# A change to a kernel

A Trainium2 kernel in Tile. Each change is traced through the code before it is run; then its result is given, and at the end why.

## The inputs

The reference program's inputs, by name, type and shape:

~~~text
x: float32 [64, 128, 512]
fside_16xSxS_0: float32 [16, 128, 128]
cond_64: float32 [64, 64]
mask_BxS_bk0: bool [64, 128]
mask_BxS_bf1: bool [64, 128]
L0_cond_g_in: float32 [512]
L0_cond_null_attn_bias: float32 [16]
L0_cond_Wq: float32 [512, 1024]
L0_cond_Wkv: float32 [512, 128]
L0_cond_Wo: float32 [1024, 512]
L0_cond_g_out: float32 [512]
L1_cond_g_norm: float32 [512]
L1_cond_Wq: float32 [512, 1024]
L1_cond_Wkv: float32 [512, 128]
L1_cond_q_scale: float32 [64]
L1_cond_k_scale: float32 [64]
L1_cond_null_attn_bias: float32 [16]
L1_cond_w0: float32 [1, 512]
L1_cond_b0: float32 [512]
L1_cond_g0: float32 [512]
L1_cond_w1: float32 [512, 512]
L1_cond_b1: float32 [512]
L1_cond_g1: float32 [512]
L1_cond_w2: float32 [512, 16]
L1_cond_b2: float32 [16]
L1_cond_Wout: float32 [1024, 512]
L1_cond_g_out: float32 [512]
~~~

## The kernel

This version passes the check below.

~~~python
from contextlib import ExitStack
import concourse.bass as bass
import concourse.tile as tile
from concourse import mybir
from concourse.masks import make_identity
from concourse._compat import with_exitstack
F32 = mybir.dt.float32
F32R = mybir.dt.float32r
I32 = mybir.dt.int32
U8 = mybir.dt.uint8
AF = mybir.ActivationFunctionType
ALU = mybir.AluOpType
AX = mybir.AxisListType
PSUM = bass.MemoryType.PSUM
P = 128
S = 128
DIM = 512
H = 16
DH = 64
NC = DIM // P
NP = H // 2
NQ = H * DH
LC, KC, VC = 0, H, H + 7 * DH
BANKS = ((0, H + 7 * DH), (VC, 7 * DH), (VC + 7 * DH, 4 * DH))
WC = H + 18 * DH
QHEADS = ((0, 6), (6, 12), (12, 16))
NV = H - 2
NVW = NV + 96
MB = 2
EPS = 1e-5
NEG = -1e38
NORM2_MIN = 1e-24
ENGINES = {
    mybir.EngineType.PE,
    mybir.EngineType.DVE,
    mybir.EngineType.Activation,
    mybir.EngineType.Pool,
}
@with_exitstack
def tile_two_attention_layers(ctx: ExitStack, tc: tile.TileContext, a, out: bass.AP):
    nc = tc.nc
    x = a["x"]
    B = x.shape[0]
    def pool(name, bufs, **kw):
        return ctx.enter_context(tc.tile_pool(name=name, bufs=bufs, **kw))
    const = pool("const", 1)
    def cons(shape, name, dt=F32):
        return const.tile(shape, dt, tag=name, name=name)
    wts = pool("wts", 1)
    stg = pool("stg", 2)
    p1 = pool("p1", 1)
    p2 = pool("p2", 2)
    p4 = pool("p4", 4)
    ps_sim = pool("ps_sim", 2, space=PSUM)
    ps_tr = pool("ps_tr", 3, space=PSUM)
    ps_q = pool("ps_q", 2, space=PSUM)
    ps_y = pool("ps_y", 1, space=PSUM)
    pdr = pool("dram", 1, space=bass.MemoryType.DRAM)
    mid = pdr.tile([B, S, DIM], F32, tag="mid", name="mid")
    bias1 = pdr.tile([P, H, S], F32, tag="bias1", name="bias1")
    ident = cons([P, P], "ident")
    neghalf = cons([P, 7], "neghalf")
    NB = 2
    kbh = [cons([P, 2, S], f"kbh{i}", F32R) for i in range(NB)]
    kbl = [cons([P, 2, S], f"kbl{i}", F32R) for i in range(NB)]
    a3s = [cons([P, 3, 32], f"a3{i}") for i in range(NB)]
    nk = cons([P, DH], "nk")
    keys = [cons([P, DH], f"nk{L}") for L in range(2)]
    nvcol = cons([P, 1], "nvcol")
    nvst = [cons([P, NVW], f"nvst{i}", F32R) for i in range(2)]
    ks2 = cons([P, DH], "ks2")
    names = (
        ("L0_cond_g_in", "L0_cond_Wq", "L0_cond_Wkv", "L0_cond_Wo", "L0_cond_g_out",
         "L0_cond_null_attn_bias"),
        ("L1_cond_g_norm", "L1_cond_Wq", "L1_cond_Wkv", "L1_cond_Wout", "L1_cond_g_out",
         "L1_cond_null_attn_bias"),
    )
    masks = (a["mask_BxS_bk0"], a["mask_BxS_bf1"])
    def pow_neghalf(t, n):
        nc.gpsimd.tensor_tensor(t, t, neghalf[:, 0:n], ALU.pow)
    def ln_stats(src, root=True):
        st = p4.tile([P, 6], F32, tag="st", name="st")
        nc.vector.bn_stats(st, src)
        mv = p4.tile([P, 2], F32, tag="mv", name="mv")
        nc.vector.bn_aggr(mv, st)
        rs = p4.tile([P, 1], F32, tag="rs", name="rs")
        if root:
            ln_root((mv, rs))
        return mv, rs
    def ln_root(stats):
        mv, rs = stats
        nc.gpsimd.tensor_scalar_add(rs, mv[:, 1:2], EPS)
        pow_neghalf(rs, 1)
    def split_lo(lo, src, hi):
        nc.vector.tensor_tensor(lo, src, hi.bitcast(F32), ALU.subtract)
    def null_values():
        for st in nvst:
            nc.gpsimd.memset(st.bitcast(F32), 0.0)
        for t in range(2):
            half = slice(t * DH, (t + 1) * DH)
            hi, lo = (st[half, NV + t : NV + t + 65 : 32] for st in nvst)
            col = nvcol[half, :].to_broadcast([DH, 3])
            nc.vector.tensor_copy(hi, col)
            split_lo(lo, col, hi)
    def prep_layer(L, w, raws):
        g_in, Wq, Wkv, _, _, nb = (a[n] for n in names[L])
        def first():
            w["gin"] = p1.tile([P, NC], F32, tag=f"gin{L}", name="gin")
            with nc.allow_non_contiguous_dma(reason="512 gains, once"):
                nc.scalar.dma_start(out=w["gin"], in_=g_in.rearrange("(c p) -> p c", p=P))
            w["nbias"] = p1.tile([P, H], F32, tag=f"nbias{L}", name="nbias")
            nc.scalar.dma_start(out=w["nbias"], in_=nb.partition_broadcast(P))
            w["wh"] = wts.tile([P, NC, WC], F32R, tag=f"wh{L}", name="wh")
            w["wl"] = wts.tile([P, NC, WC], F32R, tag=f"wl{L}", name="wl")
        def load(c):
            cs = slice(c * P, (c + 1) * P)
            raw = w["raw", c] = raws(c)
            n1 = QHEADS[0][1] * DH
            nc.sync.dma_start(out=raw[:, KC + DH : VC], in_=Wq[cs, 0:n1])
            nc.sync.dma_start(out=raw[:, VC + DH : WC], in_=Wq[cs, n1:])
            for n0, k0 in ((KC, 0), (VC, DH)):
                nc.sync.dma_start(out=raw[:, n0 : n0 + DH], in_=Wkv[cs, k0 : k0 + DH])
        def products(c):
            raw = w["raw", c]
            tag = "work" if L else ("work", "oh", "ol", "qh")[c]
            prod = w["prod", c] = p1.tile([P, H, DH], F32, tag=tag, name="prod")
            for h0, n0, nh in ((0, KC + DH, 6), (6, VC + DH, 10)):
                nc.gpsimd.tensor_tensor(
                    prod[:, h0 : h0 + nh, :],
                    raw[:, n0 : n0 + nh * DH].rearrange("p (h d) -> p h d", h=nh),
                    keys[L][:, None, :].to_broadcast([P, nh, DH]),
                    ALU.mult,
                )
        def null(c):
            nc.vector.tensor_reduce(
                w["raw", c][:, LC:KC], w["prod", c], AX.X, ALU.add
            )
        def high(c):
            nc.scalar.activation(
                w["wh"][:, c, :], w["raw", c], AF.Copy, scale=w["gin"][:, c : c + 1]
            )
        def low(c):
            nc.vector.scalar_tensor_tensor(
                w["wl"][:, c, :], w["raw", c], w["gin"][:, c : c + 1],
                w["wh"][:, c, :].bitcast(F32), ALU.mult, ALU.subtract,
            )
        return first, load, products, null, high, low
    def prep_out(L, w, raws):
        Wo = a[names[L][3]].rearrange("(c p) m -> p c m", p=P)
        tags = ("woh", "wol") if L == 0 else ("wh0", "wl0")
        def first():
            w["woh"] = wts.tile([P, NP, DIM], F32R, tag=tags[0], name="woh")
            w["wol"] = wts.tile([P, NP, DIM], F32R, tag=tags[1], name="wol")
        def load(m):
            w["rawo", m] = raws(m)
            nc.sync.dma_start(out=w["rawo", m], in_=Wo[:, 2 * m : 2 * m + 2, :])
        def split(hp):
            raw = w["rawo", hp // 2][:, hp % 2, :]
            nc.scalar.copy(w["woh"][:, hp, :], raw)
            split_lo(w["wol"][:, hp, :], raw, w["woh"][:, hp, :])
        def null_out():
            steps = []
            def mm(k, st, rhs, hp):
                if k == 0:
                    w["pn"] = ps_y.tile([96, DIM], F32, tag="y", name="pn")
                nc.tensor.matmul(
                    w["pn"], st[:, NV - 2 * hp : NV - 2 * hp + 96], rhs[:, hp, :],
                    start=(k == 0), stop=(k == 3 * NP - 1),
                )
            hi, lo = nvst
            k = 0
            for st, rhs in ((hi, w["woh"]), (hi, w["wol"]), (lo, w["woh"])):
                for hp in range(NP):
                    steps.append((mm, k, st, rhs, hp))
                    k += 1
            return steps
        def last():
            w["gout"] = p1.tile([P, DIM], F32, tag="gout", name="gout")
            nc.sync.dma_start(out=w["gout"], in_=a[names[L][4]].partition_broadcast(P))
            w["nw"] = p1.tile([96, DIM], F32R, tag="nw", name="nw")
            nc.scalar.copy(w["nw"], w["pn"])
            split_lo(w["nw"][64:96, :], w["pn"][64:96, :], w["nw"][64:96, :])
        return first, load, split, null_out, last
    def causal(bias, m):
        nc.gpsimd.affine_select(
            out=bias, in_=bias, compare_op=ALU.is_ge, fill=NEG, base=0,
            pattern=[[0, m], [-1, S]], channel_multiplier=1,
        )
    def prep_bias1():
        d = {}
        def rows():
            big = wts.tile([P, 5, DIM], F32, tag="wh1", name="rows")
            for n, name in enumerate(("w0", "b0", "g0", "b1", "g1")):
                src = a[f"L1_cond_{name}"]
                if len(src.shape) == 2:
                    src = src[0]
                d[name] = big[:, n, :]
                nc.scalar.dma_start(out=d[name], in_=src.partition_broadcast(P))
            d["w1"] = wts.tile([P, NC, DIM], F32, tag="wl1", name="w1")
            nc.sync.dma_start(
                out=d["w1"], in_=a["L1_cond_w1"].rearrange("(c p) m -> p c m", p=P)
            )
            d["w2"] = cons([P, NC, H], "w2")
            nc.scalar.dma_start(
                out=d["w2"], in_=a["L1_cond_w2"].rearrange("(c p) m -> p c m", p=P)
            )
            d["b2"] = cons([H, 1], "b2")
            nc.scalar.dma_start(out=d["b2"], in_=a["L1_cond_b2"][:, None])
            ksc = cons([P, DH], "ksc")
            nc.scalar.dma_start(out=ksc, in_=a["L1_cond_k_scale"].partition_broadcast(P))
            nc.scalar.dma_start(out=ks2, in_=a["L1_cond_q_scale"].partition_broadcast(P))
            d["ksc"] = ksc
            for n in range(2):
                d["hT", n] = stg.tile([P, NC, 2 * P], F32, tag="stage", name="hT")
        def null_key():
            nn = cons([P, 1], "nn")
            nc.vector.scalar_tensor_tensor(ks2, ks2, 8.0, d["ksc"], ALU.mult, ALU.mult)
            nc.vector.tensor_tensor(keys[1], nk, nk, ALU.mult)
            nc.vector.tensor_reduce(nn, keys[1], AX.X, ALU.add)
            nc.gpsimd.tensor_scalar_max(nn, nn, NORM2_MIN)
            pow_neghalf(nn, 1)
            nc.vector.scalar_tensor_tensor(keys[1], nk, nn, ks2, ALU.mult, ALU.mult)
        def first(t):
            d["h", t] = p1.tile([P, 2, DIM], F32, tag="work", name="h0")
            h = d["h", t][:, 0, :]
            posi = p4.tile([P, 1], I32, tag="posi", name="posi")
            nc.gpsimd.iota(posi, [[0, 1]], base=S - 1 - t * P, channel_multiplier=-1)
            pos = p4.tile([P, 1], F32, tag="pos", name="pos")
            nc.vector.tensor_copy(pos, posi)
            nc.vector.scalar_tensor_tensor(h, d["w0"], pos, d["b0"], ALU.mult, ALU.add)
            d["stats", t] = ln_stats(h)
        def second(t):
            ps = d["ps"] = ps_q.tile([P, DIM], F32, tag="q", name="ps_h1")
            for c in range(NC):
                nc.tensor.matmul(
                    ps, d["hT", 0][:, c, t * P : (t + 1) * P], d["w1"][:, c, :],
                    start=(c == 0), stop=(c == NC - 1),
                )
            d["h", t] = p1.tile([P, 2, DIM], F32, tag="work", name="h1")
            h = d["h", t][:, 0, :]
            nc.vector.tensor_tensor(h, ps, d["b1"], ALU.add)
            d["stats", t] = ln_stats(h)
        def half(n, t):
            mv, rs = d["stats", t]
            h = d["h", t][:, 0, :]
            nc.vector.scalar_tensor_tensor(
                h, h, mv[:, 0:1], d[f"g{n}"], ALU.subtract, ALU.mult
            )
            nc.vector.tensor_scalar(h, h, rs, 0.5, ALU.mult, ALU.mult)
            nc.scalar.activation(d["h", t][:, 1, :], h, AF.Tanh)
        def silu(n, t):
            h, th = (d["h", t][:, k, :] for k in range(2))
            nc.vector.scalar_tensor_tensor(h, th, 1.0, h, ALU.add, ALU.mult)
        def turn(n, t):
            ps = ps_tr.tile([P, NC, P], F32, tag="tr", name="ps_hT")
            for c in range(NC):
                nc.tensor.transpose(ps[:, c, :], d["h", t][:, 0, c * P : (c + 1) * P], ident)
            nc.vector.tensor_copy(d["hT", n][:, :, t * P : (t + 1) * P], ps)
        def table():
            pst = ps_q.tile([H, 2 * P], F32, tag="q", name="ps_table")
            for c in range(NC):
                nc.tensor.matmul(
                    pst, d["w2"][:, c, :], d["hT", 1][:, c, :],
                    start=(c == 0), stop=(c == NC - 1),
                )
            work = p1.tile([P, 2, DIM], F32, tag="work", name="table")
            tb = work[0:H, 0, 0 : 2 * P]
            nc.vector.tensor_scalar_add(tb, pst, d["b2"])
            scratch = pdr.tile([H, 2 * P], F32, tag="scratch", name="scratch")
            nc.sync.dma_start(out=scratch, in_=tb)
            d["flipped"] = wts.tile([P, H, S], F32, tag="wh1", name="flipped")
            nc.sync.dma_start(
                out=d["flipped"],
                in_=bass.AP(scratch.tensor, scratch.offset, [[1, P], [2 * P, H], [1, S]]),
            )
            rev = d["rev"] = work[:, 1, 0:P]
            nc.gpsimd.memset(rev, 0.0)
            nc.gpsimd.affine_select(
                out=rev, in_=rev, compare_op=ALU.not_equal, fill=1.0, base=-(P - 1),
                pattern=[[1, P]], channel_multiplier=1,
            )
            d["bias"] = wts.tile([P, H, S], F32, tag="wl1", name="bias1")
        def reverse(m):
            ms = slice(4 * m, 4 * m + 4)
            ps = ps_tr.tile([P, 4, S], F32, tag="tr", name="ps_rev")
            nc.tensor.matmul(ps, d["rev"], d["flipped"][:, ms, :], start=True, stop=True)
            nc.vector.tensor_copy(d["bias"][:, ms, :], ps)
            causal(d["bias"][:, ms, :], 4)
            nc.sync.dma_start(out=bias1[:, ms, :], in_=d["bias"][:, ms, :])
        steps = [(rows,), (null_key,)]
        for n, f in enumerate((first, second)):
            for t in range(2):
                steps += [(f, t), (half, n, t), (silu, n, t), (turn, n, t)]
        return steps + [(table,)] + [(reverse, m) for m in range(4)]
    madds = {}
    def mask_row(L, b):
        g = b // MB
        if (L, g) not in madds:
            mu8 = p2.tile([P, MB, S], U8, tag="mu8", name="mu8")
            nc.sync.dma_start(
                out=mu8.rearrange("p b s -> p (b s)"),
                in_=masks[L].rearrange("b s -> (b s)")[MB * g * S : MB * (g + 1) * S]
                .partition_broadcast(P),
            )
            madd = p2.tile([P, MB, S], F32, tag="madd", name="madd")
            nc.gpsimd.tensor_scalar(madd, mu8, -NEG, NEG, ALU.mult, ALU.add)
            madds[L, g] = madd
        return madds[L, g][:, b % MB, :]
    class Batch:
        def __init__(self, L, b, t):
            self.L, self.b, self.t = L, b, t
            self.pT = {}
            self.src = (x if L == 0 else mid)[b]
        def load(self):
            self.x = p2.tile([P, DIM], F32, tag="x", name="x")
            nc.sync.dma_start(out=self.x, in_=self.src)
        def reload(self):
            self.xr = p2.tile([P, DIM], F32, tag="xr", name="xr")
            nc.sync.dma_start(out=self.xr, in_=self.src)
        def stats(self):
            self.st = ln_stats(self.x, root=False)
        def root(self):
            ln_root(self.st)
        def norm(self):
            mv, rs = self.st
            nc.vector.tensor_scalar(
                self.x, self.x, mv[:, 0:1], rs, ALU.subtract, ALU.mult
            )
        def norm_T(self):
            pt = ps_tr.tile([P, NC, P], F32, tag="tr", name="pt_x")
            for c in range(NC):
                nc.tensor.transpose(pt[:, c, :], self.x[:, c * P : (c + 1) * P], ident)
            self.xh = p1.tile([P, NC, P], F32R, tag="xh", name="xh")
            self.xl = p1.tile([P, NC, P], F32R, tag="xl", name="xl")
            nc.scalar.copy(self.xh, pt)
            split_lo(self.xl, pt, self.xh)
        def project(self, w):
            self.w = w
            self.q = p1.tile([P, NQ], F32, tag="q", name="q")
            self.pss, self.rn = [], []
            self.nln = p2.tile([P, H], F32, tag="nln", name="nln")
            steps = []
            def mm(n, k, lhs, rhs, c):
                n0, nn = BANKS[n]
                if k == 0:
                    ps, tag = (ps_sim, "sim") if self.t == 0 and n == 2 else (ps_q, "q")
                    self.pss.append(ps.tile([P, nn], F32, tag=tag, name="pq"))
                nc.tensor.matmul(
                    self.pss[n], lhs[:, c, :], rhs[:, c, n0 : n0 + nn],
                    start=(k == 0), stop=(k == 3 * NC - 1),
                )
                if k == 3 * NC - 1:
                    self.take(n)
            passes = ((self.xh, w["wh"]), (self.xh, w["wl"]), (self.xl, w["wh"]))
            for n in range(3):
                for c in range(NC):
                    for k, (lhs, rhs) in enumerate(passes):
                        steps.append((mm, n, 3 * c + k, lhs, rhs, c))
            if self.t == 0:
                steps.sort(key=lambda step: step[5])
            return steps
        def take(self, n):
            ps = self.pss[n]
            nn = BANKS[n][1]
            h0, h1 = QHEADS[n]
            nh = h1 - h0
            e = nn - nh * DH
            if n == 1:
                self.v = p2.tile([P, DH], F32, tag="v", name="v")
                nc.scalar.copy(self.v, ps[:, 0:DH])
            if n == 0:
                self.kd = p1.tile([P, 2, DH], F32, tag="kd", name="kd")
            if self.L == 0:
                nc.scalar.copy(self.q[:, h0 * DH : h1 * DH], ps[:, e:nn])
                if n == 0:
                    nc.vector.tensor_scalar_mul(
                        self.kd, ps[:, None, KC:e].to_broadcast([P, 2, DH]), DH**-0.5
                    )
                    nc.vector.scalar_tensor_tensor(
                        self.nln, ps[:, LC:KC], -1.0, self.w["nbias"],
                        ALU.mult, ALU.subtract,
                    )
                return
            if n == 0:
                e = KC
            m = (nn - e) // DH
            sq = p2.tile([P, 7 * DH], F32, tag="sq", name="sq")
            nc.scalar.activation(sq[:, 0 : m * DH], ps[:, e:nn], AF.Square)
            rn = p4.tile([P, 7], F32, tag="rn", name="rn")
            self.rn.append(rn)
            nc.vector.tensor_reduce(
                rn[:, 0:m], sq[:, 0 : m * DH].rearrange("p (h d) -> p h d", d=DH),
                AX.X, ALU.add,
            )
            nc.gpsimd.tensor_scalar_max(rn[:, 0:m], rn[:, 0:m], NORM2_MIN)
            pow_neghalf(rn[:, 0:m], m)
        def scale(self, n):
            if self.L == 0:
                return
            ps, rn = self.pss[n], self.rn[n]
            h0, h1 = QHEADS[n]
            nh = h1 - h0
            e = BANKS[n][1] - nh * DH
            g = 1 if n == 0 else 0
            if n == 0:
                nc.vector.scalar_tensor_tensor(
                    self.kd, ps[:, None, KC:e].to_broadcast([P, 2, DH]), rn[:, 0:1],
                    ks2[:, None, :].to_broadcast([P, 2, DH]), ALU.mult, ALU.mult,
                )
                nc.vector.tensor_scalar_mul(self.nln, ps[:, LC:KC], -1.0)
            nc.vector.tensor_tensor(
                self.q[:, h0 * DH : h1 * DH].rearrange("p (h d) -> p h d", d=DH),
                ps[:, e : e + nh * DH].rearrange("p (h d) -> p h d", d=DH),
                rn[:, g : g + nh, None].to_broadcast([P, nh, DH]),
                ALU.mult,
            )
            nln = self.nln[:, h0:h1]
            nc.vector.tensor_tensor(nln, nln, rn[:, g : g + nh], ALU.mult)
            nc.vector.tensor_tensor(nln, nln, self.w["nbias"][:, h0:h1], ALU.subtract)
        def key_T(self):
            self.kh, self.kl = kbh[self.t % NB], kbl[self.t % NB]
            pk = ps_tr.tile([P, P], F32, tag="tr", name="pt_k")
            nc.tensor.transpose(pk, self.kd.rearrange("p t d -> p (t d)"), ident)
            for t in range(2):
                half = slice(t * DH, (t + 1) * DH)
                nc.scalar.copy(self.kh[half, t, :], pk[half, :])
            for t in range(2):
                half = slice(t * DH, (t + 1) * DH)
                split_lo(self.kl[half, t, :], pk[half, :], self.kh[half, t, :])
        def query_T(self, m):
            if m == 0:
                self.qh = p1.tile([P, NP, P], F32R, tag="qh", name="qh")
                self.ql = p1.tile([P, NP, P], F32R, tag="ql", name="ql")
            pb, pe = QHEADS[m][0] // 2, QHEADS[m][1] // 2
            pt = ps_tr.tile([P, 3, P], F32, tag="tr", name="pt_q")
            for k in range(pe - pb):
                hp = pb + k
                nc.tensor.transpose(pt[:, k, :], self.q[:, hp * P : (hp + 1) * P], ident)
            qh = self.qh[:, pb:pe, :]
            nc.scalar.copy(qh, pt[:, 0 : pe - pb, :])
            split_lo(self.ql[:, pb:pe, :], pt[:, 0 : pe - pb, :], qh)
        def mask(self):
            self.mrow = mask_row(self.L, self.b)
        def bias_mask(self, m):
            if m == 0:
                self.bm = [None] * 4
            self.bm[m] = p1.tile([P, 4, S], F32, tag=f"bm{m}", name="bm")
            nc.gpsimd.tensor_tensor(
                self.bm[m], self.w["bias"][:, 4 * m : 4 * m + 4, :],
                self.mrow[:, None, :].to_broadcast([P, 4, S]), ALU.add,
            )
        def logits(self, m):
            if m == 0:
                self.s = [None] * 4
                self.mx = p2.tile([P, H], F32, tag="mx", name="mx")
                self.den = p2.tile([P, H], F32, tag="den", name="den")
                self.a3 = a3s[self.t % NB]
            ms = slice(4 * m, 4 * m + 4)
            mx = self.mx
            s = self.s[m] = p1.tile([P, 4, S + 1], F32, tag=f"s{m}", name="s")
            sim = ps_sim.tile([P, 4, S], F32, tag="sim", name="sim")
            for k in range(2):
                hp = 2 * m + k
                o = sim[:, 2 * k : 2 * k + 2, :]
                nc.tensor.matmul(o, self.qh[:, hp, :], self.kh, start=True, stop=False)
                nc.tensor.matmul(o, self.qh[:, hp, :], self.kl, start=False, stop=False)
                nc.tensor.matmul(o, self.ql[:, hp, :], self.kh, start=False, stop=True)
            nc.vector.tensor_scalar_mul(s[:, :, S], self.nln[:, ms], -1.0)
            for k in range(4):
                h = 4 * m + k
                nc.vector.tensor_tensor_reduce(
                    s[:, k, 0:S], sim[:, k, :], self.bm[m][:, k, :], 1.0, NEG,
                    ALU.add, ALU.max, mx[:, h : h + 1],
                )
            nc.vector.scalar_tensor_tensor(
                mx[:, ms], mx[:, ms], -1.0, self.nln[:, ms], ALU.mult, ALU.min
            )
        def exps(self, m):
            s = self.s[m]
            for k in range(4):
                h = 4 * m + k
                nc.scalar.activation(
                    s[:, k, :], s[:, k, :], AF.Exp, bias=self.mx[:, h : h + 1],
                    accum_out=self.den[:, h : h + 1],
                )
        def weigh(self, m):
            ms = slice(4 * m, 4 * m + 4)
            s, den = self.s[m], self.den
            nc.vector.reciprocal(den[:, ms], den[:, ms])
            nc.gpsimd.tensor_tensor(
                s, s, den[:, ms, None].to_broadcast([P, 4, S + 1]), ALU.mult
            )
            nc.gpsimd.tensor_copy(
                self.a3[:, :, ms], s[:, None, :, S].to_broadcast([P, 3, 4])
            )
        def weights_T(self, m):
            if m % 2 == 0:
                self.pT[m // 2] = p2.tile([P, 8, P], F32, tag="pT", name="pT")
            pt = ps_tr.tile([P, 4, P], F32, tag="tr", name="pt_p")
            for k in range(4):
                nc.tensor.transpose(pt[:, k, :], self.s[m][:, k, 0:S], ident)
            o = 4 * (m % 2)
            nc.scalar.copy(self.pT[m // 2][:, o : o + 4, :], pt)
        def values(self, m):
            if m == 0:
                self.oh = p1.tile([P, NP, P], F32R, tag="oh", name="oh")
                self.ol = p1.tile([P, NP, P], F32R, tag="ol", name="ol")
            av = ps_tr.tile([P, 4, P], F32, tag="tr", name="av")
            for t in range(2):
                nc.tensor.matmul(
                    av[t * DH : (t + 1) * DH], self.v, self.pT[m][:, t::2, :],
                    start=True, stop=True,
                )
            self.av = av
            nc.scalar.copy(self.oh[:, 4 * m : 4 * m + 4, :], av)
        def values_low(self, m):
            ms = slice(4 * m, 4 * m + 4)
            split_lo(self.ol[:, ms, :], self.av, self.oh[:, ms, :])
        def null_T(self):
            pa = ps_tr.tile([96, P], F32, tag="tr", name="pt_a")
            nc.tensor.transpose(pa, self.a3.rearrange("p k h -> p (k h)"), ident)
            self.aT = p1.tile([96, P], F32R, tag="aT", name="aT")
            nc.scalar.copy(self.aT, pa)
            split_lo(self.aT[32:64, :], pa[32:64, :], self.aT[32:64, :])
        def output(self):
            w = self.w
            steps = []
            def mm(k, lhs, rhs):
                if lhs is None:
                    lhs = self.aT
                if k == 0:
                    self.y = ps_y.tile([P, DIM], F32, tag="y", name="y")
                nc.tensor.matmul(self.y, lhs, rhs, start=(k == 0), stop=(k == 3 * NP))
                if k == 3 * NP:
                    self.st = ln_stats(self.y)
            k = 0
            for c in range(NP):
                for lhs, rhs in (
                    (self.oh, w["woh"]), (self.oh, w["wol"]), (self.ol, w["woh"])
                ):
                    steps.append((mm, k, lhs[:, c, :], rhs[:, c, :]))
                    k += 1
            steps.append((mm, k, None, w["nw"]))
            return steps
        def out_norm(self):
            self.yn = p2.tile([P, DIM], F32, tag="yn", name="yn")
            nc.vector.scalar_tensor_tensor(
                self.yn, self.y, self.st[0][:, 0:1], self.w["gout"], ALU.subtract, ALU.mult
            )
        def residual(self):
            yn = self.yn
            nc.vector.scalar_tensor_tensor(yn, yn, self.st[1], self.xr, ALU.mult, ALU.add)
            nc.sync.dma_start(out=(mid if self.L == 0 else out)[self.b], in_=yn)
    def emit(steps, n=None):
        n = len(steps) if n is None else n
        for _ in range(min(n, len(steps))):
            f, *args = steps.pop(0)
            f(*args)
    items = [Batch(0, b, b) for b in range(B)] + [Batch(1, b, B + b) for b in range(B)]
    N = len(items)
    ws = ({}, {})
    def at(n):
        return items[n] if 0 <= n < N else None
    later = {}
    def spread(steps, n, place):
        for k, step in enumerate(steps):
            if step:
                later.setdefault((n + k, place), []).append(step)
    def begin():
        w = ws[0]
        raw = wts.tile([P, NC, WC], F32, tag="wh1", name="raw")
        rawo = wts.tile([P, NP, DIM], F32, tag="wl1", name="rawo")
        first, load, products, null, high, low = prep_layer(0, w, lambda c: raw[:, c, :])
        outs = prep_out(0, w, lambda m: rawo[:, 2 * m : 2 * m + 2, :])
        b = items[0]
        b.load()
        nc.scalar.dma_start(out=nk, in_=a["cond_64"][0].partition_broadcast(P))
        first()
        for c in range(NC):
            load(c)
        w["bias"] = wts.tile([P, H, S], F32, tag="bias", name="bias0")
        for m in range(4):
            ms = slice(4 * m, 4 * m + 4)
            nc.sync.dma_start(
                out=w["bias"][:, ms, :],
                in_=a["fside_16xSxS_0"].rearrange("h i j -> i h j")[:, ms, :],
            )
        items[1].load()
        outs[0]()
        for m in range(4):
            outs[1](m)
        for t in range(2):
            nc.scalar.dma_start(
                out=nvcol[t * DH : (t + 1) * DH, :], in_=a["cond_64"][1][:, None]
            )
        make_identity(nc, ident)
        nc.gpsimd.memset(neghalf, -0.5)
        nc.vector.tensor_scalar_mul(keys[0], nk, DH**-0.5)
        b.stats()
        b.root()
        b.norm()
        b.norm_T()
        for c in range(NC):
            products(c)
        for c in range(NC):
            null(c)
            high(c)
            low(c)
        null_values()
        for i in range(NB):
            nc.gpsimd.memset(kbh[i].bitcast(F32), 0.0)
            nc.gpsimd.memset(kbl[i].bitcast(F32), 0.0)
            nc.gpsimd.memset(a3s[i], 0.0)
        b.mask()
        for m in range(4):
            causal(w["bias"][:, 4 * m : 4 * m + 4, :], 4)
        return outs
    ORDER = (
        ("d", "exps", 2), ("e", "out_norm"), ("mm", 4), ("d", "weights_T", 0),
        ("mm", 4), ("d", "weigh", 2), ("d", "logits", 3),
        ("mm", 4), ("e", "residual"), ("d", "weights_T", 1), ("f", "stats"), ("d", "exps", 3),
        ("mm", 4), ("d", "weights_T", 2),
        ("mm", 4), ("d", "weigh", 3), ("b", "scale", 0),
        ("d", "values", 0), ("d", "values_low", 0),
        ("mm", 4), ("b", "key_T"), ("f", "root"),
        ("mm", 4), ("b", "query_T", 0), ("b", "bias_mask", 0),
        ("mm", 4), ("d", "weights_T", 3), ("b", "scale", 1), ("mm", 4), ("f", "norm"),
        ("prep", "dve"),
        ("out", 4), ("d", "values", 1), ("d", "values_low", 1), ("b", "bias_mask", 1),
        ("out", 2), ("b", "query_T", 1),
        ("out", 2), ("b", "logits", 0),
        ("out", 2), ("d", "null_T"), ("b", "bias_mask", 2), ("b", "scale", 2), ("b", "exps", 0),
        ("out", 2), ("b", "logits", 1), ("b", "bias_mask", 3), ("f", "mask"),
        ("prep", "pool"),
        ("out", 3), ("f", "norm_T"), ("b", "weigh", 0), ("b", "exps", 1),
        ("out", 3), ("b", "query_T", 2),
        ("out", 2), ("b", "logits", 2), ("b", "weigh", 1),
        ("out", 5),
    )
    with tc.manual_schedule(engines=ENGINES):
        _, _, split, null_out, last = begin()
        spread(prep_bias1(), 4, "dve")
        first, load, products, nulls, high, low = prep_layer(
            1, ws[1], lambda c: stg.tile([P, WC], F32, tag="stage", name="raw")
        )
        spread([(first,), (load, 0), (load, 1)], 30, "dve")
        for c in range(NC):
            spread([(products, c)], 33 + 3 * c, "pool")
            more = (load, c + 2) if c + 2 < NC else None
            spread([(nulls, c), (high, c), (low, c), more], 34 + 3 * c, "dve")
        outs1 = prep_out(1, ws[1], lambda m: stg.tile([P, 2, DIM], F32, tag="stage", name="rawo"))
        spread([(outs1[1], 0), (outs1[1], 1)], B - 2, "pool")
        for n in range(N + 2):
            who = dict(b=at(n), d=at(n - 1), e=at(n - 2), f=at(n + 1))
            b, d = who["b"], who["d"]
            if at(n + 2):
                at(n + 2).load()
            if d:
                d.reload()
            side = []
            if n == 0:
                side = [(split, hp) for hp in range(NP)]
            if n == B:
                ws[1]["bias"] = wts.tile([P, H, S], F32, tag="bias", name="bias")
                nc.sync.dma_start(out=ws[1]["bias"], in_=bias1)
                first, load, split, null_out, last = outs1
                first()
                side = [(split, 0), (split, 1), (load, 2), (split, 2), (split, 3), (load, 3)]
                side += [(split, hp) for hp in range(4, NP)]
            if n == B + 1:
                nulls = null_out()
                side = [None] + 4 * [(emit, nulls, 6)] + [(last,)]
            mms = dict(mm=b.project(ws[b.L]) if b else [], out=None)
            for name, *args in ORDER:
                if name == "prep":
                    emit(later.pop((n, args[0]), []))
                    continue
                f, *args = args
                if name in mms:
                    step = side.pop(0) if side and n else None
                    if step:
                        step[0](*step[1:])
                    if mms[name] is None:
                        mms[name] = d.output() if d else []
                        if n == 0:
                            emit(side)
                            mms[name] = null_out() + [(last,)]
                    emit(mms[name], f if n else None)
                elif who[name]:
                    getattr(who[name], f)(*args)
_INS = [
    "x", "fside_16xSxS_0", "cond_64", "mask_BxS_bk0", "mask_BxS_bf1",
    "L0_cond_g_in", "L0_cond_null_attn_bias", "L0_cond_Wq", "L0_cond_Wkv", "L0_cond_Wo",
    "L0_cond_g_out", "L1_cond_g_norm", "L1_cond_Wq", "L1_cond_Wkv", "L1_cond_q_scale",
    "L1_cond_k_scale", "L1_cond_null_attn_bias", "L1_cond_w0", "L1_cond_b0", "L1_cond_g0",
    "L1_cond_w1", "L1_cond_b1", "L1_cond_g1", "L1_cond_w2", "L1_cond_b2", "L1_cond_Wout",
    "L1_cond_g_out",
]
def kernel(**inputs):
    import numpy as _np
    import concourse.bacc as _bacc
    import concourse.tile as _tile
    from concourse import mybir as _mybir
    from concourse.bass_utils import run_bass_kernel_spmd as _run
    nc = _bacc.Bacc("TRN2", target_bir_lowering=False, num_devices=1)
    arrays, args = {}, {}
    for name in _INS:
        arr = _np.ascontiguousarray(inputs[name])
        arrays[f"in_{name}_dram"] = arr
        args[name] = nc.dram_tensor(
            f"in_{name}_dram", arr.shape, _mybir.dt.from_np(arr.dtype), kind="ExternalInput"
        ).ap()
    out = nc.dram_tensor(
        "out_0_dram", inputs["x"].shape, _mybir.dt.float32, kind="ExternalOutput"
    ).ap()
    with _tile.TileContext(nc) as tc:
        tile_two_attention_layers(tc, args, out)
    r = _run(nc, [arrays], core_ids=[0])
    return r.results[0]["out_0_dram"]
~~~

## The check

Each version is built for the chip and then run in the instruction-level simulator with its race detector on. The run must end, and the outputs must be finite and agree with the reference within bounds. A version can fail by a data race, a semaphore race, a deadlock, NaN or inf, wrong values, a read of memory that it has not written, or a refusal by the build. The simulator fills memory that was never written with NaN and refuses most reads of bytes that still belong to an earlier tile. Tile gives a tile its slot at its first write; tiles of one tag take their slots in the order in which the code first writes them, while other ready work may be reordered; a deadlock over slots is found when the kernel is built.

## Change 1, to the kernel above

~~~diff
--- before.py
+++ after.py
@@ -496,6 +496,8 @@
         def weights_T(self, m):
             if m % 2 == 0:
                 self.pT[m // 2] = p2.tile([P, 8, P], F32, tag="pT", name="pT")
+            tt = p1.tile([P, 4, 4, 32], F32, tag="work", name="tt")
+            for kb in range(1): nc.vector.transpose(tt.rearrange("p k h q -> p h k q"), self.s[m][:, :, 0:S].rearrange("p h (k q) -> p h k q", q=32))
             pt = ps_tr.tile([P, 4, P], F32, tag="tr", name="pt_p")
             for k in range(4):
                 nc.tensor.transpose(pt[:, k, :], self.s[m][:, k, 0:S], ident)
~~~

### Trace

1. One hunk, in `weights_T(m)`. Line one makes `tt`, `[P, 4, 4, 32]` F32, from `p1` (one buffer) under tag "work". Line two runs once (`range(1)`) and issues `nc.vector.transpose` from `self.s[m][:, :, 0:S]` into `tt`. It adds no PSUM bank, explicit semaphore or new tag.

2. Shapes. `s` is `[P, 4, 129]`; columns 0:128 viewed as h, k, q give `[128, 4, 4, 32]` with steps 129, 32, 1. The output view has the same sizes with steps 32, 128, 1. Largest input offset is 3·129 + 3·32 + 31 = 514, inside the 516 elements of the row. Output reaches 96 + 384 + 31 = 511, inside 512. VectorE reads and writes SBUF, and both dims are multiples of 32, as the VectorE page of the Trainium skill wants for its 32×32 transpose. Each operand has one partition dim and three free dims. The printed lines show nothing illegal here.

3. Space. Does the tag grow? `tt` takes 512·4 = 2048 bytes per partition; `prod`, `h0` and `table` take 1024·4 = 4096 under the same tag. The slot already has the larger size, so nothing grows.

4. Source bytes. For `weights_T(0)`, `exps(0)` and `weigh(0)` wrote `s[0]` in the previous trip, when this batch was `b`. For m = 2, `weigh` 2 comes in ORDER before the second `weights_T` group reaches `("d", "weights_T", 2)`; for m = 3, `weigh` 3 precedes `("d", "weights_T", 3)`. All four cover columns 0:S first. The read only adds an accessor to `s[m]`, whose next first write, in the next batch's `logits(m)`, comes later in program order. That question closes.

5. Does anything consume `tt`? No printed line reads it. `pt` and `pT` still come from the PE transposes of `self.s[m]`, so values are unaffected. What stays open is the slot.

6. Who else uses the single "work" slot? `begin` puts `products(0)` there, with `null(0)` reading it in `begin` before any `weights_T`; that use ends in time. The bias table then uses it: `first(t)` makes `h0`, `second(t)` makes `h1`, `table` makes `work`. Layer 1 `products(c)` makes `prod`.

7. When do those live? `spread(prep_bias1(), 4, "dve")` puts one step per trip: `rows` n=4, `null_key` n=5, `first(0)` n=6, `half(0,0)` n=7, `silu(0,0)` n=8, `turn(0,0)` n=9, `first(1)` n=10. So `h0` is first written in trip 6 and last read by the PE transposes in `turn` in trip 9.

8. Early trips by hand. n=0: `d` is None, no `tt`. n=1: four `tt` tiles go through the slot; each has one writer and no reader, so each hands over after its DVE instruction. The trips through 5 are the same. n=6: all four `weights_T` calls come before `("prep", "dve")`, then `first(0)` takes the slot for `h0`.

9. n=7: `("d", "weights_T", 0)` is the fourth entry of ORDER. Its DVE transpose is `tt`'s first write and needs the slot. `h0` holds it until its last accessor. Those accessors are `half(0,0)` at the dve place later in trip 7, `silu(0,0)` in trip 8 and `turn(0,0)` in trip 9. Could `half` go ahead of the `tt` write? Both are DVE instructions, and DVE is in `ENGINES`, passed to `tc.manual_schedule(engines=ENGINES)`; the surrounding hand-made ORDER relies on program order there. The VectorE queue is strict FIFO by the TensorE page of the Trainium skill. So the transpose waits for the release of `h0`, and that release waits for `half`, which stands behind the transpose.

10. Can another slot break the circle? `p1 = pool("p1", 1)` gives one. Tag order also requires `tt` of trip 7 after `h0` and before the `h0` of trip 10. No second address is available.

11. Remaining users. `h1` repeats the pattern. Layer 1 `products(0)` writes `prod` at the pool place in trip 33 and `nulls` reads it on DVE in trip 34, after that trip's four `weights_T` calls: the same circle. `table` fills `work` in trip 22, and `reverse(m)` reads `d["rev"]`, a slice of it, in trips 23 to 26, again with `tt` writes between.

12. Weighing. Operand legality, space, source coverage and values close. The slot circle first met at trip 7 follows from program order on DVE and does not depend on timing. It should be found when the kernel is built and slots are assigned, as a deadlock. The smaller risk is a builder refusal of the four-dimensional transpose operands. Forecast: deadlock over tag "work".

Verdict before the run: it deadlocks (chance of passing: 4 in 100).

### Result

The version deadlocked.

~~~text
DeadlockException: Deadlock detected!
Tile gout_18679 (needed by I-18680, InstDMACopy from kernel.py::179) is waiting for a slot of tag 'gout' (without tag= or offset=, a tile's tag is its name) of pool 'p1' (bufs=1); all of that tag's slots are held by gout_339.
Tile mu8_3496 (needed by I-3497, InstDMACopy from kernel.py::300) is waiting for a slot of tag 'mu8' (without tag= or offset=, a tile's tag is its name) of pool 'p2' (bufs=2); all of that tag's slots are held by mu8_2357, mu8_2922.
Tile xr_2421 (needed by I-2422, InstDMACopy from kernel.py::319) is waiting for a slot of tag 'xr' (without tag= or offset=, a tile's tag is its name) of pool 'p2' (bufs=2); all of that tag's slots are held by xr_1847, xr_2137.
Tile x_2419 (needed by I-2420, InstDMACopy from kernel.py::316) is waiting for a slot of tag 'x' (without tag= or offset=, a tile's tag is its name) of pool 'p2' (bufs=2); all of that tag's slots are held by x_1845, x_2135.
Tile tt_2153 (needed by I-2154, InstStreamTranspose from kernel.py::500) is waiting for a slot of tag 'work' of pool 'p1' (bufs=1); all of that tag's slots are held by h0_1995.
If the tiles on a line above must be live at the same time, raise bufs= for their tag or give some of them another tag.
  line 718, in kernel: with _tile.TileContext(nc) as tc:
~~~

## Trying a fix

Step 9 found this circle: `tt_2153`, first written by `I-2154` (kernel.py::500), waits for the one "work" slot of `p1`, held by `h0_1995`. The `gout`, `mu8`, `xr` and `x` lines are likely work stalled behind it. Where it stands, `tt` needs a tag with a slot whose release does not stand behind the write of `tt`.

~~~diff
--- before.py
+++ after.py
@@ -497,5 +497,5 @@
             if m % 2 == 0:
                 self.pT[m // 2] = p2.tile([P, 8, P], F32, tag="pT", name="pT")
-            tt = p1.tile([P, 4, 4, 32], F32, tag="work", name="tt")
+            tt = p2.tile([P, 4, 4, 32], F32, tag="yn", name="tt")
             for kb in range(1): nc.vector.transpose(tt.rearrange("p k h q -> p h k q"), self.s[m][:, :, 0:S].rearrange("p h (k q) -> p h k q", q=32))
             pt = ps_tr.tile([P, 4, P], F32, tag="tr", name="pt_p")
~~~

`yn` has two slots of 2048 bytes, exactly what `tt` needs, so space does not grow; a separate tag would lift a hand total of 211776 bytes past the limit of about 208 KiB. Each `yn` ends with `residual` and its DMA, and only `weights_T(0)` falls between `out_norm` and `residual`. It has the other slot, and no `tt` has a reader, so no release stands behind a waiter. The remaining risk is a refusal or fault of the four-dimensional transpose in the simulator. Chance of passing: 91 in 100.

The patched version passed the check.

The run confirms that the circle on "work" is gone, that the four-head transpose builds and runs, and that the borrowed `yn` slots bring no new deadlock; the patched version was not run on a chip. The patch cures the fault for the check and keeps the whole transpose. It gives up some freedom in tag `yn`: a `tt` may have to wait for an earlier `residual` store. The byte total was counted by hand and not tested.

## Why change 1 failed

The deciding rule comes from the check's text: a tile takes its slot at its first write, and tiles of one tag are first written in code order. Under `tc.manual_schedule(engines=ENGINES)`, VectorE keeps program order, which the code suggests and the message bears out. The first write of `tt` in trip 7 therefore waits for `h0`, while `half(0,0)`, which the release of `h0` needs, stands behind that write on VectorE. Before the change, `h0`, `h1`, `table` and `prod` followed one another in the slot, with no write of another "work" tile between the first and last use of any of them.

On a chip. The build stops while the instructions are being ordered, so no program exists and nothing reaches a chip.

The trace in hindsight. The forecast was right. Step 9 decided it, prepared by the trip count in step 7 and the early trips in step 8. Step 9 took program order on VectorE from `manual_schedule` and the look of `ORDER`, whose inner workings are not printed; the message bears it out. The result settles the choice of holder and waiter, `h0` against `tt`. The further circles of step 11, at `h1`, `prod` and `table`, were not seen, since the build stopped at the first; the patched version has none of them with `tt`, because it left the tag. Step 12's doubt about a refusal of the transpose operands is met: the patched version builds and runs the same four-head form.

To carry over. When a change puts a scratch tile under an existing tag, list the tiles of that tag that can hold its slots when the new first write comes. Check whether a use that must come before one of those slots is released stands behind that write, directly on an engine kept in program order or through what it waits for on another engine. With one slot, a single such holder is enough for a deadlock.
